# Local-window attention mask moved from a TensorE accumulation to a VectorE add, with maxima and exponentials taken from SBUF

A Trainium2 kernel in raw Bass, reviewed for correctness before it was run.

## The reference

~~~python
import numpy as np
import jax
import jax.numpy as jnp
def _softmax(x, axis=-1):
    return jax.nn.softmax(x, axis=axis)
def _gelu(x):
    return jax.nn.gelu(x, approximate=True)
def _silu(x):
    return jax.nn.silu(x)
def _sigmoid(x):
    return jax.nn.sigmoid(x)
def _layernorm(x, axis=-1, eps=1e-05):
    m = jnp.mean(x, axis=axis, keepdims=True)
    v = jnp.var(x, axis=axis, keepdims=True)
    return (x - m) / jnp.sqrt(v + eps)
def _scatter_add(tgt, idx, src, axis=0):
    return tgt.at[idx].add(src)
def _segment_sum(src, seg, n):
    return jax.ops.segment_sum(src, seg, n)
kernel_name = 'mk_prb_d1_jaxref_r4_b4dbb0'
def setup_inputs(seed: int=0):
    np.random.seed(seed)
    _w = jnp.asarray
    def _L0_attn_setup():
        import jax, jax.numpy as jnp
        import numpy as np
        D_MODEL = 512
        N_HEADS = 16
        N_KV_HEADS = 4
        D_K = D_MODEL // N_HEADS
        N_REP = N_HEADS // N_KV_HEADS
        WINDOW = 128
        RMS_EPS = 1e-08
        ROPE_BASE = 10000.0
        MASK_FILL = -10000.0
        def _rmsnorm(x, w):
            rms = jnp.sqrt(jnp.mean(x * x, axis=-1, keepdims=True) + RMS_EPS)
            return x / rms * w
        def _rope(x, cos, sin):
            B, S, H, dk = x.shape
            xr = x.reshape(B, S, H, dk // 2, 2)
            x1, x2 = (xr[..., 0], xr[..., 1])
            c = cos[None, :, None, :]
            s = sin[None, :, None, :]
            o1 = x1 * c - x2 * s
            o2 = x1 * s + x2 * c
            return jnp.stack([o1, o2], axis=-1).reshape(B, S, H, dk)
        key = jax.random.key(seed)
        ks = jax.random.split(key, 10)
        B, S = (2, 512)
        std = 1.0 / np.sqrt(D_MODEL)
        inp = {'x': jax.random.normal(ks[0], (B, S, D_MODEL), dtype=jnp.float32), 'Wq': jax.random.normal(ks[1], (D_MODEL, D_MODEL), dtype=jnp.float32) * std, 'bq': jnp.zeros((D_MODEL,), dtype=jnp.float32), 'Wk': jax.random.normal(ks[2], (N_KV_HEADS * D_K, D_MODEL), dtype=jnp.float32) * std, 'bk': jnp.zeros((N_KV_HEADS * D_K,), dtype=jnp.float32), 'Wv': jax.random.normal(ks[3], (N_KV_HEADS * D_K, D_MODEL), dtype=jnp.float32) * std, 'bv': jnp.zeros((N_KV_HEADS * D_K,), dtype=jnp.float32), 'Wo': jax.random.normal(ks[4], (D_MODEL, D_MODEL), dtype=jnp.float32) * std, 'bo': jnp.zeros((D_MODEL,), dtype=jnp.float32), 'qn_w': jnp.ones((D_K,), dtype=jnp.float32), 'kn_w': jnp.ones((D_K,), dtype=jnp.float32), 'scale': jnp.asarray(1.0 / np.sqrt(D_K), dtype=jnp.float32)}
        return inp
    _L0_attn_in = _L0_attn_setup()
    def _L0_ffn_setup():
        import jax, jax.numpy as jnp
        import numpy as np
        import math
        N_EMBD = 512
        N_HEAD = 16
        HEAD_DIM = N_EMBD // N_HEAD
        B, T = (2, 512)
        key = jax.random.key(seed)
        k1, k2, k3 = jax.random.split(key, 3)
        x = jax.random.normal(k1, (B, T, N_EMBD), dtype=jnp.float32)
        W_gate = jax.random.normal(k2, (N_HEAD, N_EMBD), dtype=jnp.float32) * 0.02
        W_qkv = jax.random.normal(k3, (3 * N_EMBD, N_EMBD), dtype=jnp.float32) * 0.02
        return {'x': x, 'W_gate': W_gate, 'W_qkv': W_qkv}
    _L0_ffn_in = _L0_ffn_setup()
    _d = {'L0_attn_x': _L0_attn_in['x'], 'L0_attn_Wq': _L0_attn_in['Wq'], 'L0_attn_bq': _L0_attn_in['bq'], 'L0_attn_Wk': _L0_attn_in['Wk'], 'L0_attn_bk': _L0_attn_in['bk'], 'L0_attn_Wv': _L0_attn_in['Wv'], 'L0_attn_bv': _L0_attn_in['bv'], 'L0_attn_Wo': _L0_attn_in['Wo'], 'L0_attn_bo': _L0_attn_in['bo'], 'L0_attn_qn_w': _L0_attn_in['qn_w'], 'L0_attn_kn_w': _L0_attn_in['kn_w'], 'L0_attn_scale': _L0_attn_in['scale'], 'L0_ffn_W_gate': _L0_ffn_in['W_gate'], 'L0_ffn_W_qkv': _L0_ffn_in['W_qkv']}
    _x0 = _d['L0_attn_x']
    _d['L0_attn_x'] = jax.random.normal(jax.random.fold_in(jax.random.key(seed), 1), (2, 1024, 512), dtype=_x0.dtype)
    del _x0
    return _d
def reference(L0_attn_x, L0_attn_Wq, L0_attn_bq, L0_attn_Wk, L0_attn_bk, L0_attn_Wv, L0_attn_bv, L0_attn_Wo, L0_attn_bo, L0_attn_qn_w, L0_attn_kn_w, L0_attn_scale, L0_ffn_W_gate, L0_ffn_W_qkv):
    def _L0_attn_ref(x, Wq, bq, Wk, bk, Wv, bv, Wo, bo, qn_w, kn_w, scale):
        import jax, jax.numpy as jnp
        import numpy as np
        D_MODEL = 512
        N_HEADS = 16
        N_KV_HEADS = 4
        D_K = D_MODEL // N_HEADS
        N_REP = N_HEADS // N_KV_HEADS
        WINDOW = 128
        RMS_EPS = 1e-08
        ROPE_BASE = 10000.0
        MASK_FILL = -10000.0
        def _rmsnorm(x, w):
            rms = jnp.sqrt(jnp.mean(x * x, axis=-1, keepdims=True) + RMS_EPS)
            return x / rms * w
        def _rope(x, cos, sin):
            B, S, H, dk = x.shape
            xr = x.reshape(B, S, H, dk // 2, 2)
            x1, x2 = (xr[..., 0], xr[..., 1])
            c = cos[None, :, None, :]
            s = sin[None, :, None, :]
            o1 = x1 * c - x2 * s
            o2 = x1 * s + x2 * c
            return jnp.stack([o1, o2], axis=-1).reshape(B, S, H, dk)
        B, S, D = x.shape
        q = (x @ Wq.T + bq).reshape(B, S, N_HEADS, D_K)
        k = (x @ Wk.T + bk).reshape(B, S, N_KV_HEADS, D_K)
        v = (x @ Wv.T + bv).reshape(B, S, N_KV_HEADS, D_K)
        q = _rmsnorm(q, qn_w)
        k = _rmsnorm(k, kn_w)
        inv_freq = 1.0 / ROPE_BASE ** (jnp.arange(0, D_K, 2, dtype=jnp.float32) / D_K)
        t = jnp.arange(S, dtype=jnp.float32)
        freqs = t[:, None] * inv_freq[None, :]
        cos, sin = (jnp.cos(freqs), jnp.sin(freqs))
        q = _rope(q, cos, sin)
        k = _rope(k, cos, sin)
        q = q.transpose(0, 2, 1, 3)
        k = k.transpose(0, 2, 1, 3)
        v = v.transpose(0, 2, 1, 3)
        k = jnp.repeat(k, N_REP, axis=1)
        v = jnp.repeat(v, N_REP, axis=1)
        scores = jnp.einsum('bhqd,bhkd->bhqk', q, k) * scale
        idx = jnp.arange(S)
        causal = idx[:, None] < idx[None, :]
        local = jnp.abs(idx[:, None] - idx[None, :]) > WINDOW // 2
        mask = causal | local
        scores = jnp.where(mask[None, None, :, :], MASK_FILL, scores)
        attn = jax.nn.softmax(scores, axis=-1)
        out = jnp.einsum('bhqk,bhkd->bhqd', attn, v)
        out = out.transpose(0, 2, 1, 3).reshape(B, S, D)
        return out @ Wo.T + bo
    def _L0_ffn_ref(x, W_gate, W_qkv):
        import jax, jax.numpy as jnp
        import numpy as np
        import math
        N_EMBD = 512
        N_HEAD = 16
        HEAD_DIM = N_EMBD // N_HEAD
        B, T = (2, 512)
        Bb, Tt, C = x.shape
        H, hd = (N_HEAD, HEAD_DIM)
        gating = jax.nn.softmax(x @ W_gate.T, axis=-1)
        idx = jnp.argmax(gating, axis=-1)
        indicator = jax.nn.one_hot(idx, H, dtype=gating.dtype)
        top1_val = jnp.max(gating, axis=-1, keepdims=True)
        gating_top1 = indicator * top1_val
        qkv = x @ W_qkv.T
        q, k, v = jnp.split(qkv, 3, axis=-1)
        k = k.reshape(Bb, Tt, H, hd)
        v = v.reshape(Bb, Tt, H, hd)
        k_shared = jnp.einsum('bth,bthd->btd', indicator, k)
        v_shared = jnp.einsum('bth,bthd->btd', gating_top1, v)
        q = q.reshape(Bb, Tt, H, hd).transpose(0, 2, 1, 3)
        att = jnp.einsum('bhqd,bkd->bhqk', q, k_shared) * (1.0 / math.sqrt(hd))
        causal = jnp.tril(jnp.ones((Tt, Tt), dtype=bool))
        att = jnp.where(causal[None, None, :, :], att, -jnp.inf)
        att = jax.nn.softmax(att, axis=-1)
        y = jnp.einsum('bhqk,bkd->bhqd', att, v_shared)
        y = y.transpose(0, 2, 1, 3).reshape(Bb, Tt, C)
        return y
    x = L0_attn_x
    xn = _layernorm(x, axis=-1)
    x = x + _L0_attn_ref(xn, L0_attn_Wq, L0_attn_bq, L0_attn_Wk, L0_attn_bk, L0_attn_Wv, L0_attn_bv, L0_attn_Wo, L0_attn_bo, L0_attn_qn_w, L0_attn_kn_w, L0_attn_scale) + _L0_ffn_ref(xn, L0_ffn_W_gate, L0_ffn_W_qkv)
    return x
_drawn_inputs = setup_inputs
def setup_inputs(seed=0):
    import zlib
    import numpy as np
    out = dict(_drawn_inputs(seed))
    spreads = {'L0_attn_bq': (0.0, 0.449),
     'L0_attn_bk': (0.0, 0.679),
     'L0_attn_bv': (0.0, 0.1),
     'L0_attn_bo': (0.0, 0.1),
     'L0_attn_qn_w': (1.0, 0.6),
     'L0_attn_kn_w': (1.0, 0.2)}
    factors = {'L0_ffn_W_gate': 3.505}
    for name, (base, spread) in spreads.items():
        noise = np.random.default_rng([zlib.crc32(name.encode()), seed]).standard_normal(out[name].shape)
        drawn = base * np.exp(spread * noise) if base else spread * noise
        out[name] = jnp.asarray(drawn.astype(out[name].dtype))
    for name, factor in factors.items():
        out[name] = (out[name] * factor).astype(out[name].dtype)
    return out
~~~

## The kernel before

This version passed the check below.

Parts that the change does not touch are left out, as marked.

~~~python
import concourse.bass as bass
import numpy as np
from concourse import mybir
from collections import deque
from contextlib import ExitStack
P = 128
D = 512
KC = D // P
H, HKV, DK = 16, 4, 32
REP = H // HKV
B, S = 2, 1024
TOK = B * S
TILES = TOK // P
PAIR = 2 * P
ROUNDS = TOK // PAIR
HALF = 64
NEG = -1.0e30
LN_EPS, RMS_EPS = 1e-5, 1e-8
HD = H * DK
NH = H + HKV
C_Q, C_KVG, C_FK, C_FV = 0, HD, HD + 2 * HKV * DK + H, 2 * HD + 2 * HKV * DK + H
W_COLS = C_FV + HD
N_QKV = HD + 2 * HKV * DK
KV = 2 * HKV * DK
HALVES = 3 * DK
QUADS, QW = P // DK, P // REP
KEYS = HALF + QW
VW = 64
IT = S // P
HG = HD // P
HQ = H // HG
UNITS_ROUTED = B * HG
MAXIMA = [(i, h, c0) for i in range(IT) for c0 in range(0, (i + 1) * P, 512) for h in range(HQ)]
S_BANKS, ST_BANKS = 4, 3
RING_P_LOC = 3
ROUTED_SCALE = float(DK) ** -0.5
PRODUCTS = [(i, j) for i in range(IT) for j in (i, *range(i))]
RING = 12
PAIR_OF = {}
# ... lines 40 to 42 left out
ENDS_PAIR = list(PAIR_OF)
SUMS = 6
SUMMER = {u: "V" if u == UNITS_ROUTED - 1 else "G" for u in range(UNITS_ROUTED)}
F32, F32R = mybir.dt.float32, mybir.dt.float32r
ALU, ACT, AX = mybir.AluOpType, mybir.ActivationFunctionType, mybir.AxisListType
PIECES = ("kvg", "q", "fk", "fv", "qt", "wo")
COLS = {"q": (C_Q, HD), "kvg": (C_KVG, C_FK - C_KVG), "fk": (C_FK, HD), "fv": (C_FV, HD), "qt": (0, HD), "wo": (0, D)}
UNITS = [("kvg", 0), ("q", 0), ("fk", 0), ("kvg", 1), ("fv", 0), ("qt", 0), ("qt", 1), ("q", 1), ("fk", 1),
         ("fv", 1), ("qt", 2), ("qt", 3)]
LAST_UNITS = [("kvg", 0), ("q", 0), ("fk", 0), ("kvg", 1), ("q", 1), ("fk", 1), ("fv", 0), ("fv", 1), ("qt", 0),
              ("qt", 1), ("qt", 2), ("qt", 3)]
LAST_UNIT = UNITS[-1]
FIRST_UNITS = UNITS
LAST_TILE = (ROUNDS - 1, 1)
EARLY_SCORES = (2, 2)
LAST_CHUNKS = [(ROUNDS - 1, 2), (ROUNDS - 1, 3)]
HOP = 0.2
SLACK = 0.6
VALUES_AT_ONCE = 4
Q_LANDS = 6.0
ROOM = 0.1
TURN = 0.15
PART = IT // 2
FIRST_LANDS = 11.0
MAX_EVERY = 3.0
RAWS = 4
X_LANDS = 6.0
# ... lines 70 to 127 left out
def make_plan():
# ... lines 129 to 270 left out
    def attend(m, a):
# ... lines 272 to 275 left out
        yield 0.45, [("A", 0.6)]
        p.take("tp1", ("k_t", m, a), ("k_t_r", (m, a)))
        do("k_t", m, a)
        p.turned.add((m, a))
        yield 0.12, [("A", 0.3)]
        if (m, a) == (0, 0):
            do("masks")
            yield 0, [("A", 1.2)]
            make_pieces(len(PIECES))
        while not win_ready(*range(HKV)) or m and (m - 1, a) not in p.transposed or pieces_made[0] < len(PIECES):
            yield None
        for g in range(HKV):
            p.take(("win", g), ("scores", m, a, g), ("p_exp", (m, a, g)))
            win_free[g] = None
        do("scores", m, a)
        yield 1.6, []
        do("maxima", m, a)
        yield 0, [("V", 1.75)]
        do("weights", m, a)
        def exps_end(end):
            win_free[:] = [end - 1.1 * (HKV - 1 - g) + HOP for g in range(HKV)]
        yield 0, [("A", 4.4)], exps_end
        do("sums", m, a)
        yield 0, [("V", 2.0)]
        do("scaled", m, a)
        do("res_bias", m, a)
        yield 0, [("G", 2.9)], lambda end: p.busy(end, ("G", 1.3))
        yield 0, [("", SLACK)]
        for quad in range(QUADS):
            while not win_ready(quad):
                yield None
            win_free[quad] = None
            p.take(("win", quad), ("p_t", m, a, quad), ("p_t_r", (m, a, quad)))
            do("p_t", m, a, quad)
# ... lines 310 to 560 left out
class Mark:
    def __init__(self, sem, at):
        self.sem, self.at, self.count = sem, at, 0
    def did(self, key=None, inc=1):
        self.count += inc
        self.at[key] = self.count
# ... lines 567 to 570 left out
        return self.sem, self.count
class Lane:
    def __init__(self, engine):
        self.engine, self.seen = engine, {}
    def wait_ge(self, sem, value):
        if self.seen.get(sem.name, 0) < value:
            self.seen[sem.name] = value
            self.engine.wait_ge(sem, value)
MARKS = (
    "x_in xn_r ln_seq ln_b_r ln_v_r ln_y_r rms_v_r rms_m_r seq "
    "xt_mm xt_hi xt_lo gemm_mm gemm_read kv_r sq_r rms_r rope_ab rope_sum rope_r "
    "g_sum_r g_top_r picked_fk picked_fv fk_hi fk_lo fk_dup fv_out qt_hi q_stored0 q_stored1 q_last0 q_last1 fk_mm fk_out "
    "v_pad v_out0 v_out1 v_in0 v_in1 q_t_mm q_t_r k_t_mm k_t_r s_mm s_max p_exp masks l_sum l_rec p_r pt_mm "
    "p_t_r pv_mm at_hi at_lo wo_mm res_bias res_r res_in0 res_in1 res_stored0 res_stored1 "
    "q_in00 q_in01 q_in02 q_in03 q_in10 q_in11 q_in12 q_in13 "
    "r_in0 r_in1 rs_mm rs_max r_hi r_lo r_mm r_t r_row r_row_lo rst_mm rp_exp rp_diag rp_pair rp_pair_v rpv rsum ro_r ro_mm ro_rec "
    " ro_norm ro_out ro_out_v stored0 stored1 masked first_in first_mm first_max raw_used raw_in0 raw_in1 raw_in2 raw_in3 w_hi ident_in bias_in rope_in mask_in bias_o_in filled tables warmed"
).split()
def mixed_attention_kernel(nc, counts, x, w_tok, w_qt, w_o, b_qkv, b_o, w_norm, scale, rope, ident, mask, rows, rank,
                           out):
    plan = make_plan()
    top = ExitStack()
    def sb(ctx, name, shape, dt=F32):
        return ctx.enter_context(nc.sbuf_tensor(name, shape, dt))
    def pb(ctx, name, shape):
        return ctx.enter_context(nc.psum_tensor(name, shape, F32))
    M = {name: Mark(top.enter_context(nc.semaphore(name)), counts.setdefault(name, {})) for name in MARKS}
    def freed(room, step):
        event = plan.turn[room, step]
        return M[event[0]].of(event[1]) if event else None
    q_parts = nc.dram_tensor("q_parts", (2, DK, TILES, H, P), F32, kind="Internal").ap()
    v_rows = nc.dram_tensor("v_rows", (B, HALF + S, HKV * DK), F32, kind="Internal").ap()
    partial = nc.dram_tensor("partial", (TOK, D), F32, kind="Internal").ap()
    idt = sb(top, "idt", [P, P])
    k_stack = sb(top, "k_stack", [P, TOK], F32R)
    v_all = sb(top, "v_all", [P, TILES, VW])
    one = ExitStack()
    w_tok_p = [sb(one, f"w_tok{n}", [P, KC, W_COLS], F32R) for n in range(2)]
    w_qt_p = [sb(one, f"w_qt{n}", [P, KC, HD], F32R) for n in range(2)]
    w_o_p = [sb(one, f"w_o{n}", [P, KC, D], F32R) for n in range(2)]
    cos_t = sb(one, "cos_t", [P, S // P, 2, DK])
    sin_t = sb(one, "sin_t", [P, S // P, 2, DK])
    bias = sb(one, "bias", [P, N_QKV])
    bias_o = sb(one, "bias_o", [P, D])
    rank_t = sb(one, "rank_t", [P, H])
    l_mask = sb(one, "l_mask", [P, 2, QUADS * KEYS], F32R)
    l_rows = sb(one, "l_rows", [P, REP, QW], F32R)
    k_t = sb(one, "k_t", [P, HALF + S])
    q_t = sb(one, "q_t", [P, 2, QUADS, REP, QW])
    v_win = [[sb(one, f"v_win0{a}", [P, QUADS, HKV * DK]) for a in range(2)]]
    l_max, l_sum, l_rec = (sb(one, n, [P, 2, H]) for n in ("l_max", "l_sum", "l_rec"))
    x_ln = sb(one, "x_ln", [P, 2, D])
    stats = sb(one, "stats", [P, 2, 6])
    moments = sb(one, "moments", [P, 2, 2])
    ln_v, ln_y, ln_t, ln_b = (sb(one, n, [P, 2]) for n in ("ln_v", "ln_y", "ln_t", "ln_b"))
    minus_half = sb(one, "minus_half", [P, 1])
    xt = [[sb(one, f"xt{n}{r}", [P, KC, PAIR], F32R) for n in range(2)] for r in range(2)]
    qt = [sb(one, f"qt{n}", [P, 2, PAIR], F32R) for n in range(2)]
    qkv = [sb(one, f"qkv{a}", [P, N_QKV]) for a in range(2)]
# ... lines 630 to 637 left out
    g_max, g_sum, g_top, g_rank = (sb(one, n, [P, 2]) for n in ("g_max", "g_sum", "g_top", "g_rank"))
    warm = sb(one, "warm", [P, 1])
    q_first = sb(one, "q_first", [P, HQ, P], F32R)
    diagonal = sb(one, "diagonal", [P, 512])
    r_first = sb(one, "r_first", [P, IT, HQ])
    g_exp, g_score = (sb(one, n, [P, 2, H]) for n in ("g_exp", "g_score"))
    over = ExitStack()
    raw = [sb(over, f"raw{n}", [P, KC, (COLS["kvg"][1], HD, HD, HD)[n]]) for n in range(RAWS)]
    rope_t = sb(over, "rope_t", [P, S // P, 2, DK])
    norm_w = sb(over, "norm_w", [P, 2, 2, DK])
    scale_t = sb(over, "scale_t", [P, 1])
    mask_t = sb(over, "mask_t", [P, 2, QUADS * KEYS])
    rows_t = sb(over, "rows_t", [P, REP, QW])
    over.close()
    v_win += [[sb(one, f"v_win1{a}", [P, QUADS, HKV * DK]) for a in range(2)]]
    x_res = sb(one, "x_res", [P, 4, D])
    p_loc = [sb(one, f"p_loc{a}", [P, HKV, QUADS, KEYS]) for a in range(2)]
    p_loc_t = [sb(one, f"p_loc_t{n}", [P, HKV, P]) for n in range(QUADS)]
    attn_t = [sb(one, f"attn_t{n}", [P, KC, P], F32R) for n in range(2)]
    psum1 = ExitStack()
    gemm = [pb(psum1, f"gemm{n}", [P, 512]) for n in range(2)]
    tp1 = pb(psum1, "tp1", [P, 4, P])
    win = pb(psum1, "win", [P, HKV, 512])
    av = pb(psum1, "av", [P, QUADS, REP, QW])
    first_scores = av[:, :, :, :].rearrange("p a b c -> p (a b c)")
# ... lines 663 to 666 left out
    class Room:
        def __init__(self, tensor):
# ... lines 669 to 672 left out
            self.used = 0
        def piece(self, *dims, rows=P):
            size = int(np.prod(dims))
            part = self.flat[0:rows, self.used:self.used + size]
# ... lines 677 to 708 left out
    DST = {"kvg": w_tok_p, "q": w_tok_p, "fk": w_tok_p, "fv": w_tok_p, "qt": w_qt_p, "wo": w_o_p}
    SRC = {"kvg": w_tok, "q": w_tok, "fk": w_tok, "fv": w_tok, "qt": w_qt, "wo": w_o}
# ... lines 711 to 730 left out
    def tensor_program(e):
        lane = Lane(e)
        for step, *key in plan.steps:
# ... lines 734 to 743 left out
            elif step == "gemm":
# ... lines 745 to 755 left out
                else:
                    tile = (0, 1 if kind == "qt" else a)
                    if kc == 0:
                        lane.wait_ge(*M["w_hi"].of(piece))
                        lane.wait_ge(*M["xt_hi"].of(tile))
                    if kc == 1:
                        lane.wait_ge(*M["xt_lo"].of(tile))
                    if kc == 2:
                        lane.wait_ge(*M["raw_used"].of(piece))
# ... lines 765 to 776 left out
            elif step == "q_t":
# ... lines 778 to 781 left out
                for c in range(REP):
                    i = e.transpose(tp1[:, c, :], qkv[a][:, c * P:(c + 1) * P], idt[:, :])
                i.then_inc(*M["q_t_mm"].did((m, a)))
            elif step == "k_t":
                m, a = key
                if free := freed("tp1", ("k_t", m, a)):
                    lane.wait_ge(*free)
                e.transpose(tp1[:, 0, :], qkv[a][:, HD:HD + P], idt[:, :]).then_inc(*M["k_t_mm"].did((m, a)))
            elif step == "fk_stack":
                m, = key
                lane.wait_ge(*M["fk_lo"].of((m, 1)))
                lane.wait_ge(*M["fk_dup"].of((m, 1)))
                if free := freed("tp1", ("fk_stack", m)):
                    lane.wait_ge(*free)
                for a in range(2):
                    i = e.transpose(tp1[0:HALVES, a, :], fk_stack[a][:, 0:HALVES], idt[:, :])
                i.then_inc(*M["fk_mm"].did(m))
            elif step == "scores":
                m, a = key
                b, i = divmod(2 * m + a, IT)
                lane.wait_ge(*M["q_t_r"].of((m, a)))
                lane.wait_ge(*M["k_t_r"].of((m, a)))
                if i == 0:
                    lane.wait_ge(*M["filled"].of("all"))
                    lane.wait_ge(*M["masks"].of("all"))
                for g in range(HKV):
                    if free := freed(("win", g), ("scores", m, a, g)):
                        lane.wait_ge(*free)
                for quad in range(QUADS):
                    k0 = i * P + quad * QW
                    for g in range(HKV):
                        d = slice(g * DK, (g + 1) * DK)
                        mm = e.matmul(win[:, g, quad * KEYS:(quad + 1) * KEYS],
                                      q_t[d, a, quad, :, :].rearrange("p h q -> p (h q)"), k_t[d, k0:k0 + KEYS],
                                      start=True, stop=False)
                    for g in range(HKV):
                        d, keys = slice(g * DK, (g + 1) * DK), slice(quad * KEYS, (quad + 1) * KEYS)
                        mm = e.matmul(win[:, g, keys], l_rows[d, :, :].rearrange("p h q -> p (h q)"),
                                      l_mask[d, int(i > 0), keys], start=False, stop=True)
                mm.then_inc(*M["s_mm"].did((m, a)))
            elif step == "p_t":
                m, a, quad = key
                lane.wait_ge(*M["p_r"].of((m, a)))
                if free := freed(("win", quad), ("p_t", m, a, quad)):
                    lane.wait_ge(*free)
                for g in range(HKV):
                    i = e.transpose(win[0:KEYS, quad, g * P:(g + 1) * P], p_loc[a][:, g, quad, :], idt[:, :])
                i.then_inc(*M["pt_mm"].did((m, a, quad)))
            elif step == "values":
                m, a = key
                lane.wait_ge(*M["p_t_r"].of((m, a, QUADS - 1)))
                lane.wait_ge(*M[f"v_in{a}"].of(m))
                if free := freed("av", ("values", m, a)):
                    lane.wait_ge(*free)
                for quad in range(QUADS):
                    for g in range(HKV):
                        d = slice(g * DK, (g + 1) * DK)
                        mm = e.matmul(av[d, quad, :, :], v_win[m % 2][a][0:KEYS, quad, d], p_loc_t[quad][0:KEYS, g, :],
                                      start=True, stop=True)
                mm.then_inc(*M["pv_mm"].did((m, a)))
            elif step == "project":
                m, a, kc = key
# ... lines 844 to 855 left out
            elif step == "first_max":
# ... lines 857 to 863 left out
                e.matmul(first_scores[:, 0:cols], q_first[0:HALVES, h, :], k_stack[0:HALVES, c0:c0 + cols], start=True,
                         stop=True).then_inc(*M["first_mm"].did(t))
            elif step == "row_scores":
                u, hg, b, t = key
# ... lines 868 to 940 left out
    def vector_program(e):
        lane = Lane(e)
        seq, ln_seq = M["seq"], M["ln_seq"]
        for step, *key in plan.steps:
# ... lines 945 to 1003 left out
            elif step == "picked":
                n, kind, a = key
                g = gemm[plan.turn["bank", ("gemm", n, kind, a)]]
                lane.wait_ge(*M["gemm_mm"].of((n, kind, a)))
                lane.wait_ge(*seq.of(("rank", n, a)))
                if a or n:
                    before = (n, 0) if a else (n - 1, 1)
# ... lines 1011 to 1021 left out
                e.tensor_reduce(chosen[kind, a], picked[kind][:, :].rearrange("p (d h) -> p d h", h=H), AX.X,
                                ALU.add).then_inc(*M[f"picked_{kind}"].did((n, a)))
            elif step == "fk_lo":
                n, a = key
# ... lines 1026 to 1028 left out
                e.tensor_reduce(dst[:, 2 * DK:3 * DK], chosen_and_minus_hi, AX.X,
                                ALU.add).then_inc(*M["fk_lo"].did((n, a)))
            elif step == "q_biased":
                n, a = key
                g = gemm[plan.turn["bank", ("gemm", n, "q", a)]]
                lane.wait_ge(*M["gemm_mm"].of((n, "q", a)))
                if n:
                    lane.wait_ge(*M["q_t_mm"].of((n - 1, a)))
                e.tensor_tensor(qkv[a][:, 0:HD], g[:, :], bias[:, 0:HD], ALU.add).then_inc(
                    *M["gemm_read"].did((n, "q", a)))
            elif step == "q_rms":
                n, a = key
                lane.wait_ge(*M["sq_r"].of((n, a)))
                if n or a:
                    lane.wait_ge(*M["rms_m_r"].of(tile_before(n, a)))
                e.tensor_reduce(rms_t[:, :], rope_sq[:, :, :], AX.X, ALU.add).then_inc(*M["rms_v_r"].did((n, a)))
            elif step == "qt":
                n, c = key
                g = gemm[plan.turn["bank", ("gemm", n, "qt", c)]]
                lane.wait_ge(*M["qt_hi"].of((n, c)))
                e.tensor_tensor(qt_of(1, n, c), qt_of(0, n, c).bitcast(F32), g[:, 0:PAIR],
                                ALU.subtract).then_inc(*M["gemm_read"].did((n, "qt", c)))
            elif step == "maxima":
                m, a = key
                lane.wait_ge(*M["s_mm"].of((m, a)))
                if m:
                    lane.wait_ge(*M["p_exp"].of((m - 1, a, HKV - 1)))
                e.tensor_reduce(l_max[:, a, :].rearrange("p (g s) -> p g s", g=HKV),
                                win[:, :, 0:QUADS * KEYS].rearrange("p g (s k) -> p g s k", s=QUADS), AX.X, ALU.max,
                                negate=True).then_inc(*M["s_max"].did((m, a)))
            elif step == "sums":
                m, a = key
                lane.wait_ge(*M["p_exp"].of((m, a, HKV - 1)))
                if m:
                    lane.wait_ge(*M["p_r"].of((m - 1, a)))
                e.tensor_reduce(l_sum[:, a, :], p_loc[a][:, :, :, :].rearrange("p g s k -> p (g s) k"), AX.X,
                                ALU.add).then_inc(*M["l_sum"].did((m, a)))
                lane.wait_ge(*M["l_sum"].of((m, a)))
                e.reciprocal(l_rec[:, a, :], l_sum[:, a, :]).then_inc(*M["l_rec"].did((m, a)))
            elif step == "attn":
                m, a = key
# ... lines 1070 to 1073 left out
            elif step == "project" and key[2] == KC - 1:
# ... lines 1075 to 1077 left out
                lane.wait_ge(*M["res_bias"].of((m, a)))
                e.tensor_tensor(x_res[:, room(m, a), :], g[:, :], x_res[:, room(m, a), :], ALU.add).then_inc(*M["res_r"].did((m, a)))
            elif step == "first_max":
                t, = key
# ... lines 1082 to 1085 left out
                if c0 + cols < (i + 1) * P:
                    e.tensor_reduce(dst, first_scores[:, 0:cols], AX.X, ALU.max).then_inc(*M["first_max"].did(t))
                    continue
                if t == 0:
# ... lines 1090 to 1093 left out
                e.tensor_tensor_reduce(
                    out=first_scores[:, 0:cols], in0=first_scores[:, 0:cols], in1=diagonal[:, 512 - cols:512],
                    scale=1.0, scalar=dst if c0 else NEG, op0=ALU.add, op1=ALU.max, accum_out=dst).then_inc(
                        *M["first_max"].did(t))
            elif step == "row_scores":
# ... lines 1099 to 1125 left out
            elif step == "key_scores":
# ... lines 1127 to 1129 left out
                if k in PAIR_OF and SUMMER[u] == "V":
# ... lines 1131 to 1137 left out
                    e.tensor_tensor(p_sum[n % SUMS][:, :, :], p_t[(k - 1) % RING][:, :, :], p[:, :, :],
                                    ALU.add).then_inc(*M["rp_pair_v"].did((u, k)))
            elif step == "finish":
                u, hg, b, i = key
# ... lines 1142 to 1149 left out
                if i or u:
                    lane.wait_ge(*M["ro_norm"].of((u, i - 1) if i else (u - 1, IT - 1)))
                e.reciprocal(o_rec[:, :], sums[:, :, 0]).then_inc(*M["ro_rec"].did((u, i)))
                lane.wait_ge(*M["ro_rec"].of((u, i)))
                e.tensor_tensor(rows.rearrange("p (h d) -> p h d", h=HQ), values,
                                o_rec[:, :].unsqueeze(2).to_broadcast([P, HQ, DK]), ALU.mult).then_inc(
                                    *M["ro_norm"].did((u, i)))
                if i % PART == PART - 1 and SUMMER[u] == "V":
# ... lines 1158 to 1160 left out
                    e.tensor_tensor(out_sb[b][:, rows, :], out_sb[b][:, rows, :], res[b][:, rows, :],
                                    ALU.add).then_inc(*M["ro_out_v"].did((u, i)))
    def scalar_program(e):
        lane = Lane(e)
        e.dma_start(idt[:, :], ident).then_inc(*M["ident_in"].did("all", inc=16))
        e.dma_start(rope_t[:, :, :, :], rope.rearrange("(t p) a d -> p t a d", p=P)).then_inc(
            *M["rope_in"].did(inc=16))
        for dst, src in ((rank_t, rank), (bias, b_qkv)):
            e.dma_start(dst[:, :], src.to_broadcast(dst.shape)).then_inc(*M["bias_in"].did("all", inc=16))
        for dst, src in ((norm_w[:, :, :, :].rearrange("p a b d -> p (a b d)"), w_norm), (scale_t[:, :], scale)):
            e.dma_start(dst, src.to_broadcast(dst.shape)).then_inc(*M["rope_in"].did("all", inc=16))
        lane.wait_ge(*M["filled"].of("half"))
        e.activation(warm[:, :], minus_half[:, :], ACT.Exp).then_inc(*M["warmed"].did())
        for step, *key in plan.steps:
            if step == "w_hi":
                n, = key
                c0, cols = COLS[PIECES[n]]
                lane.wait_ge(*M[f"raw_in{raw_of(n)}"].of(n))
                e.activation(DST[PIECES[n]][0][:, :, c0:c0 + cols], raw[raw_of(n)][:, :, 0:cols], ACT.Copy).then_inc(
                    *M["w_hi"].did(n))
            elif step == "masks":
                lane.wait_ge(*M["mask_in"].of("all"))
                e.activation(l_mask[:, :, :], mask_t[:, :, :], ACT.Copy).then_inc(*M["masks"].did())
                e.activation(l_rows[:, :, :], rows_t[:, :, :], ACT.Copy).then_inc(*M["masks"].did("all"))
            elif step == "x_norm":
                n, a = key
                lane.wait_ge(*M["ln_b_r"].of(n))
                e.activation(x_ln[:, a, :], x_ln[:, a, :], ACT.Identity, bias=ln_b[:, a:a + 1],
                             scale=ln_y[:, a:a + 1]).then_inc(*M["xn_r"].did((n, a)))
            elif step == "x_t":
                n, a = key
                if n >= 2:
                    lane.wait_ge(*M["gemm_mm"].of((n - 2, *LAST_UNIT)))
                lane.wait_ge(*M["xt_mm"].of((n, a)))
                e.activation(xt[n % 2][0][:, :, a * P:(a + 1) * P], tp1[:, :, :], ACT.Copy).then_inc(
                    *M["xt_hi"].did((n, a)))
            elif step == "gate_sum":
                n, a = key
                lane.wait_ge(*M["gemm_read"].of((n, "kvg", a)))
                if n:
                    lane.wait_ge(*M["g_top_r"].of((n - 1, a)))
                e.activation(g_exp[:, a, :], g_exp[:, a, :], ACT.Exp, accum_out=g_sum[:, a:a + 1]).then_inc(
                    *M["g_sum_r"].did((n, a)))
            elif step == "fv_out":
# ... lines 1205 to 1209 left out
                e.activation(v_all[:, 2 * n + a:2 * n + a + 1, 0:DK], chosen["fv", a].unsqueeze(1), ACT.Copy,
                             scale=g_top[:, a:a + 1]).then_inc(*M["fv_out"].did((n, a)))
            elif step == "fk_hi":
                n, a = key
                dst = fk_stack[a]
                lane.wait_ge(*M["picked_fk"].of((n, a)))
                if n:
                    lane.wait_ge(*M["fk_mm"].of(n - 1))
                e.activation(dst[:, 0:DK].bitcast(F32R), chosen["fk", a], ACT.Copy).then_inc(*M["fk_hi"].did((n, a)))
                e.activation(dst[:, DK:2 * DK].bitcast(F32R), chosen["fk", a], ACT.Copy, scale=-1.0).then_inc(
                    *M["fk_dup"].did((n, a)))
            elif step == "q_square":
# ... lines 1222 to 1228 left out
            elif step == "qt":
# ... lines 1230 to 1236 left out
                lane.wait_ge(*M["gemm_mm"].of((n, "qt", c)))
                e.activation(qt_of(0, n, c), g[:, 0:PAIR], ACT.Copy).then_inc(*M["qt_hi"].did((n, c)))
            elif step == "q_t":
                m, a = key
                lane.wait_ge(*M["q_t_mm"].of((m, a)))
                if m:
                    lane.wait_ge(*M["s_mm"].of((m - 1, a)))
                e.activation(q_t[:, a, :, :, :].rearrange("p s h q -> p h s q"),
                             tp1[:, :, :].rearrange("p h (s q) -> p h s q", s=QUADS), ACT.Copy).then_inc(
                                 *M["q_t_r"].did((m, a)))
            elif step == "k_t":
                m, a = key
                b, i = divmod(2 * m + a, IT)
                lane.wait_ge(*M["k_t_mm"].of((m, a)))
                e.activation(k_t[:, HALF + i * P:HALF + (i + 1) * P], tp1[:, 0, :], ACT.Copy).then_inc(
                    *M["k_t_r"].did((m, a)))
            elif step == "fk_stack":
                m, = key
                lane.wait_ge(*M["fk_mm"].of(m))
                e.activation(k_stack[0:HALVES, 2 * m * P:2 * m * P + PAIR].rearrange("p (a t) -> p a t", a=2),
                             tp1[0:HALVES, 0:2, :], ACT.Copy).then_inc(*M["fk_out"].did(m))
            elif step == "weights":
                m, a = key
                lane.wait_ge(*M["s_max"].of((m, a)))
                if m:
                    lane.wait_ge(*M["pt_mm"].of((m - 1, a, QUADS - 1)))
                for g in range(HKV):
                    for quad in range(QUADS):
                        n = g * QUADS + quad
                        i = e.activation(p_loc[a][:, g, quad, :], win[:, g, quad * KEYS:(quad + 1) * KEYS], ACT.Exp,
                                         bias=l_max[:, a, n:n + 1])
                    i.then_inc(*M["p_exp"].did((m, a, g)))
            elif step == "p_t":
                m, a, quad = key
                lane.wait_ge(*M["pt_mm"].of((m, a, quad)))
                if m or a:
                    lane.wait_ge(*M["pv_mm"].of(tile_before(m, a)))
                e.activation(p_loc_t[quad][0:KEYS, :, :].rearrange("p g q -> p (g q)"), win[0:KEYS, quad, :],
                             ACT.Copy).then_inc(*M["p_t_r"].did((m, a, quad)))
            elif step == "attn":
                m, a = key
                lane.wait_ge(*M["pv_mm"].of((m, a)))
                if m or a:
                    lane.wait_ge(*M["wo_mm"].of(tile_before(m, a)))
                e.activation(attn_t[0][:, :, :].rearrange("p h (s q) -> p s h q", s=QUADS), av[:, :, :, :],
                             ACT.Copy).then_inc(*M["at_hi"].did((m, a)))
            elif step == "max_in_rows":
                u, b = key
                hi = r_max_t[:, 0, :]
                lane.wait_ge(*M["r_mm"].of(u))
                if u:
                    lane.wait_ge(*M["r_row"].of(u - 1))
                e.activation(hi.bitcast(F32R), max_rows(u), ACT.Copy, scale=-1.0).then_inc(*M["r_t"].did(u))
                lane.wait_ge(*M["r_t"].of(u))
                if u >= 2:
                    lane.wait_ge(*M["rst_mm"].of((u - 2, len(PRODUCTS) - 1)))
                e.dma_start(row_of(b, 0), hi.bitcast(F32)).then_inc(*M["r_row"].did(u, inc=16))
            elif step == "key_scores":
                u, b, k = key
                lane.wait_ge(*M["rst_mm"].of((u, k)))
                if u == 0 and k < RING:
                    if k < 2 * RING_P_LOC:
                        lane.wait_ge(*M["p_t_r"].of((*last_tile, QUADS - 1)))
                    elif k < 2 * RING_P_LOC + QUADS:
                        lane.wait_ge(*M["pv_mm"].of(last_tile))
                    else:
                        lane.wait_ge(*M["gemm_read"].of((ROUNDS - 1, *LAST_UNIT)))
                if k >= RING or u:
# ... lines 1305 to 1307 left out
                    lane.wait_ge(*(paired(w, done) if done in PAIR_OF else M["rsum"].of((w, done))))
                e.activation(p_t[k % RING][:, :, :], st_ps[k % ST_BANKS][:, :, :], ACT.Exp, scale=ROUTED_SCALE).then_inc(
                    *M["rp_exp"].did((u, k)))
            elif step == "row_done":
# ... lines 1312 to 1325 left out
    def gpsimd_program(e):
# ... lines 1327 to 1330 left out
        for step, *key in plan.steps:
# ... lines 1332 to 1417 left out
            elif step == "routed_rooms":
                lane.wait_ge(*M["xt_mm"].of(last_tile))
                e.memset(causal[:, :], 0.0).then_inc(*M["masked"].did())
                lane.wait_ge(*M["masked"].now())
                e.nop(nofuse=True)
                e.affine_select(out=causal[:, S - P:S], in_=causal[:, S - P:S], compare_op=ALU.is_ge, fill=NEG,
                                base=0, pattern=[[-1, P]], channel_multiplier=1).then_inc(*M["masked"].did("all"))
            elif step == "key_scores":
                u, b, k = key
# ... lines 1427 to 1434 left out
                elif k in PAIR_OF and SUMMER[u] == "G":
# ... lines 1436 to 1444 left out
                    e.tensor_tensor(p_sum[n % SUMS][:, :, :], p_t[(k - 1) % RING][:, :, :], p[:, :, :],
                                    ALU.add).then_inc(*M["rp_pair"].did((u, k)))
            elif step == "finish":
                u, hg, b, i = key
                if i % PART == PART - 1 and SUMMER[u] == "G":
# ... lines 1450 to 1452 left out
                    e.tensor_tensor(out_sb[b][:, rows, :], out_sb[b][:, rows, :], res[b][:, rows, :],
                                    ALU.add).then_inc(*M["ro_out"].did((u, i)))
    def sync_program(e):
        lane = Lane(e)
        for step, *key in plan.steps:
            if step == "w_load":
                n, = key
                c0, cols = COLS[PIECES[n]]
                if n >= RAWS:
                    lane.wait_ge(*M["raw_used"].of(n - RAWS + 1))
                e.dma_start(raw[raw_of(n)][:, :, 0:cols],
                            SRC[PIECES[n]][:, c0:c0 + cols].rearrange("(k p) c -> p k c", p=P)).then_inc(
                                *M[f"raw_in{raw_of(n)}"].did(n, inc=16))
            elif step == "late_constants":
                e.dma_start(mask_t[:, :, :], mask).then_inc(*M["mask_in"].did(inc=16))
                e.dma_start(rows_t[:, :, :].rearrange("p h q -> p (h q)"), rows).then_inc(
                    *M["mask_in"].did("all", inc=16))
                e.dma_start(bias_o[:, :], b_o.to_broadcast(bias_o.shape)).then_inc(
                    *M["bias_o_in"].did("all", inc=16))
            elif step == "x_load":
                n, = key
                if n:
                    lane.wait_ge(*M["xt_mm"].of((n - 1, 1)))
                e.dma_start(x_ln[:, :, :], x[n * PAIR:(n + 1) * PAIR, :].rearrange("(a p) c -> p a c", p=P)).then_inc(
                    *M["x_in"].did(n, inc=16))
            elif step == "qt":
                n, c = key
                lane.wait_ge(*M["gemm_read"].of((n, "qt", c)))
                e.nop(nofuse=True)
# ... lines 1482 to 1486 left out
            elif step == "res_load":
# ... lines 1488 to 1490 left out
                elif m == 0:
                    lane.wait_ge(*M["raw_used"].of(len(PIECES) - 1))
                    lane.wait_ge(*M["tables"].of("all"))
                    lane.wait_ge(*M["masks"].of("all"))
                e.dma_start(x_res[:, room(m, a), :], x[m * PAIR + a * P:m * PAIR + (a + 1) * P, :]).then_inc(
                    *M[f"res_in{a}"].did(m, inc=16))
            elif step == "v_out":
                n, a = key
                b, i = divmod(2 * n + a, IT)
                if (n, a) == (0, 0):
                    lane.wait_ge(*M["filled"].of("pad"))
                    for s in range(B):
                        e.dma_start(v_rows[s, 0:HALF, :], k_t[:, 0:HALF]).then_inc(*M["v_pad"].did("all", inc=16))
                lane.wait_ge(*M["kv_r"].of((n, a)))
                e.dma_start(v_rows[b, HALF + i * P:HALF + (i + 1) * P, :], qkv[a][:, NH * DK:N_QKV]).then_inc(
                    *M[f"v_out{a}"].did(n, inc=16))
            elif step == "v_in":
                m, a = key
                b, i = divmod(2 * m + a, IT)
                if (m, a) == (0, 0):
                    lane.wait_ge(*M["v_pad"].of("all"))
                lane.wait_ge(*M[f"v_out{a}"].of(m))
                if m or a:
# ... lines 1514 to 1589 left out
def local_mask():
# ... lines 1591 to 1594 left out
    return np.tile(np.where(both, 0.0, NEG).astype(np.float32).reshape(QW, 2, QUADS * KEYS), (REP, 1, 1))
# ... lines 1596 to 1600 left out
def kernel(**inputs):
# ... lines 1602 to 1616 left out
    arrays = {
        "x": a["L0_attn_x"].reshape(TOK, D),
        "w_tok": np.concatenate([wq, wk, a["L0_attn_Wv"], a["L0_ffn_W_gate"], by_column(fk),
                                 by_column(fv)], 0).T,
        "w_qt": fq.T,
        "w_o": by_rep(a["L0_attn_Wo"].T),
        "b_qkv": np.concatenate([by_rep(heads(a["L0_attn_bq"])), heads(a["L0_attn_bk"]), a["L0_attn_bv"]])[None, :],
        "b_o": a["L0_attn_bo"][None, :],
        "w_norm": np.concatenate([qn[even_first], kn[even_first], qn[odd_first], kn[odd_first]])[None, :],
        "scale": a["L0_attn_scale"].reshape(1, 1),
        "rope": rope_table(),
        "ident": np.eye(P, dtype=np.float32),
        "mask": local_mask(),
        "rows": np.tile(np.eye(QW, dtype=np.float32), (HKV, REP)),
        "rank": (H - np.arange(H, dtype=np.float32))[None, :],
    }
    arrays = {k: np.ascontiguousarray(v) for k, v in arrays.items()}
    counts = {}
    for _ in range(2):
        nc = bacc.Bacc("TRN2", target_bir_lowering=False, num_devices=1)
        args = [nc.dram_tensor(k, v.shape, mybir.dt.from_np(v.dtype), kind="ExternalInput").ap()
                for k, v in arrays.items()]
        out = nc.dram_tensor("out", (TOK, D), F32, kind="ExternalOutput").ap()
        mixed_attention_kernel(nc, counts, *args, out)
    r = run_bass_kernel_spmd(nc, [arrays], core_ids=[0])
    return r.results[0]["out"].reshape(B, S, D)
~~~

## The change

The change stops adding the window mask to the local scores through a second set of matmuls. VectorE instead adds an SBUF mask to the PSUM scores and writes the result straight into `p_loc`. The row maxima and the exponentials then work on `p_loc` in place, so the four `win` banks are released after one VectorE pass instead of after sixteen exponentials. The helper operand `rows`, with its tiles, load and copy, is removed.

~~~diff
--- before.py
+++ after.py
@@ -284,18 +284,20 @@
             make_pieces(len(PIECES))
         while not win_ready(*range(HKV)) or m and (m - 1, a) not in p.transposed or pieces_made[0] < len(PIECES):
             yield None
         for g in range(HKV):
-            p.take(("win", g), ("scores", m, a, g), ("p_exp", (m, a, g)))
+            p.take(("win", g), ("scores", m, a, g), ("masked_s", (m, a)))
             win_free[g] = None
         do("scores", m, a)
-        yield 1.6, []
+        yield 1.0, []
+        do("masked", m, a)
+        def masked_end(end):
+            win_free[:] = [end + HOP] * HKV
+        yield 0, [("V", 1.65)], masked_end
         do("maxima", m, a)
         yield 0, [("V", 1.75)]
         do("weights", m, a)
-        def exps_end(end):
-            win_free[:] = [end - 1.1 * (HKV - 1 - g) + HOP for g in range(HKV)]
-        yield 0, [("A", 4.4)], exps_end
+        yield 0, [("A", 4.0)]
         do("sums", m, a)
         yield 0, [("V", 2.0)]
         do("scaled", m, a)
         do("res_bias", m, a)
@@ -579,15 +581,15 @@
 MARKS = (
     "x_in xn_r ln_seq ln_b_r ln_v_r ln_y_r rms_v_r rms_m_r seq "
     "xt_mm xt_hi xt_lo gemm_mm gemm_read kv_r sq_r rms_r rope_ab rope_sum rope_r "
     "g_sum_r g_top_r picked_fk picked_fv fk_hi fk_lo fk_dup fv_out qt_hi q_stored0 q_stored1 q_last0 q_last1 fk_mm fk_out "
-    "v_pad v_out0 v_out1 v_in0 v_in1 q_t_mm q_t_r k_t_mm k_t_r s_mm s_max p_exp masks l_sum l_rec p_r pt_mm "
+    "v_pad v_out0 v_out1 v_in0 v_in1 q_t_mm q_t_r k_t_mm k_t_r s_mm masked_s s_max p_exp masks l_sum l_rec p_r pt_mm "
     "p_t_r pv_mm at_hi at_lo wo_mm res_bias res_r res_in0 res_in1 res_stored0 res_stored1 "
     "q_in00 q_in01 q_in02 q_in03 q_in10 q_in11 q_in12 q_in13 "
     "r_in0 r_in1 rs_mm rs_max r_hi r_lo r_mm r_t r_row r_row_lo rst_mm rp_exp rp_diag rp_pair rp_pair_v rpv rsum ro_r ro_mm ro_rec "
     " ro_norm ro_out ro_out_v stored0 stored1 masked first_in first_mm first_max raw_used raw_in0 raw_in1 raw_in2 raw_in3 w_hi ident_in bias_in rope_in mask_in bias_o_in filled tables warmed"
 ).split()
-def mixed_attention_kernel(nc, counts, x, w_tok, w_qt, w_o, b_qkv, b_o, w_norm, scale, rope, ident, mask, rows, rank,
+def mixed_attention_kernel(nc, counts, x, w_tok, w_qt, w_o, b_qkv, b_o, w_norm, scale, rope, ident, mask, rank,
                            out):
     plan = make_plan()
     top = ExitStack()
     def sb(ctx, name, shape, dt=F32):
@@ -612,10 +614,9 @@
     sin_t = sb(one, "sin_t", [P, S // P, 2, DK])
     bias = sb(one, "bias", [P, N_QKV])
     bias_o = sb(one, "bias_o", [P, D])
     rank_t = sb(one, "rank_t", [P, H])
-    l_mask = sb(one, "l_mask", [P, 2, QUADS * KEYS], F32R)
-    l_rows = sb(one, "l_rows", [P, REP, QW], F32R)
+    l_mask = sb(one, "l_mask", [P, 2, QUADS * KEYS])
     k_t = sb(one, "k_t", [P, HALF + S])
     q_t = sb(one, "q_t", [P, 2, QUADS, REP, QW])
     v_win = [[sb(one, f"v_win0{a}", [P, QUADS, HKV * DK]) for a in range(2)]]
     l_max, l_sum, l_rec = (sb(one, n, [P, 2, H]) for n in ("l_max", "l_sum", "l_rec"))
@@ -646,9 +647,8 @@
     rope_t = sb(over, "rope_t", [P, S // P, 2, DK])
     norm_w = sb(over, "norm_w", [P, 2, 2, DK])
     scale_t = sb(over, "scale_t", [P, 1])
     mask_t = sb(over, "mask_t", [P, 2, QUADS * KEYS])
-    rows_t = sb(over, "rows_t", [P, REP, QW])
     over.close()
     v_win += [[sb(one, f"v_win1{a}", [P, QUADS, HKV * DK]) for a in range(2)]]
     x_res = sb(one, "x_res", [P, 4, D])
     p_loc = [sb(one, f"p_loc{a}", [P, HKV, QUADS, KEYS]) for a in range(2)]
@@ -802,9 +802,8 @@
                 lane.wait_ge(*M["q_t_r"].of((m, a)))
                 lane.wait_ge(*M["k_t_r"].of((m, a)))
                 if i == 0:
                     lane.wait_ge(*M["filled"].of("all"))
-                    lane.wait_ge(*M["masks"].of("all"))
                 for g in range(HKV):
                     if free := freed(("win", g), ("scores", m, a, g)):
                         lane.wait_ge(*free)
                 for quad in range(QUADS):
@@ -812,13 +811,9 @@
                     for g in range(HKV):
                         d = slice(g * DK, (g + 1) * DK)
                         mm = e.matmul(win[:, g, quad * KEYS:(quad + 1) * KEYS],
                                       q_t[d, a, quad, :, :].rearrange("p h q -> p (h q)"), k_t[d, k0:k0 + KEYS],
-                                      start=True, stop=False)
-                    for g in range(HKV):
-                        d, keys = slice(g * DK, (g + 1) * DK), slice(quad * KEYS, (quad + 1) * KEYS)
-                        mm = e.matmul(win[:, g, keys], l_rows[d, :, :].rearrange("p h q -> p (h q)"),
-                                      l_mask[d, int(i > 0), keys], start=False, stop=True)
+                                      start=True, stop=True)
                 mm.then_inc(*M["s_mm"].did((m, a)))
             elif step == "p_t":
                 m, a, quad = key
                 lane.wait_ge(*M["p_r"].of((m, a)))
@@ -1047,15 +1042,23 @@
                 g = gemm[plan.turn["bank", ("gemm", n, "qt", c)]]
                 lane.wait_ge(*M["qt_hi"].of((n, c)))
                 e.tensor_tensor(qt_of(1, n, c), qt_of(0, n, c).bitcast(F32), g[:, 0:PAIR],
                                 ALU.subtract).then_inc(*M["gemm_read"].did((n, "qt", c)))
+            elif step == "masked":
+                m, a = key
+                lane.wait_ge(*M["s_mm"].of((m, a)))
+                lane.wait_ge(*M["masks"].of("all"))
+                if m:
+                    lane.wait_ge(*M["pt_mm"].of((m - 1, a, QUADS - 1)))
+                seen = l_mask[:, int((2 * m + a) % IT > 0), :].unsqueeze(1).to_broadcast([P, HKV, QUADS * KEYS])
+                e.tensor_tensor(p_loc[a][:, :, :, :].rearrange("p g s k -> p g (s k)"), win[:, :, 0:QUADS * KEYS], seen,
+                                ALU.add).then_inc(*M["masked_s"].did((m, a)))
             elif step == "maxima":
                 m, a = key
-                lane.wait_ge(*M["s_mm"].of((m, a)))
+                lane.wait_ge(*M["masked_s"].of((m, a)))
                 if m:
                     lane.wait_ge(*M["p_exp"].of((m - 1, a, HKV - 1)))
-                e.tensor_reduce(l_max[:, a, :].rearrange("p (g s) -> p g s", g=HKV),
-                                win[:, :, 0:QUADS * KEYS].rearrange("p g (s k) -> p g s k", s=QUADS), AX.X, ALU.max,
+                e.tensor_reduce(l_max[:, a, :], p_loc[a][:, :, :, :].rearrange("p g s k -> p (g s) k"), AX.X, ALU.max,
                                 negate=True).then_inc(*M["s_max"].did((m, a)))
             elif step == "sums":
                 m, a = key
                 lane.wait_ge(*M["p_exp"].of((m, a, HKV - 1)))
@@ -1179,10 +1182,9 @@
                 e.activation(DST[PIECES[n]][0][:, :, c0:c0 + cols], raw[raw_of(n)][:, :, 0:cols], ACT.Copy).then_inc(
                     *M["w_hi"].did(n))
             elif step == "masks":
                 lane.wait_ge(*M["mask_in"].of("all"))
-                e.activation(l_mask[:, :, :], mask_t[:, :, :], ACT.Copy).then_inc(*M["masks"].did())
-                e.activation(l_rows[:, :, :], rows_t[:, :, :], ACT.Copy).then_inc(*M["masks"].did("all"))
+                e.activation(l_mask[:, :, :], mask_t[:, :, :], ACT.Copy).then_inc(*M["masks"].did("all"))
             elif step == "x_norm":
                 n, a = key
                 lane.wait_ge(*M["ln_b_r"].of(n))
                 e.activation(x_ln[:, a, :], x_ln[:, a, :], ACT.Identity, bias=ln_b[:, a:a + 1],
@@ -1257,14 +1259,12 @@
                              tp1[0:HALVES, 0:2, :], ACT.Copy).then_inc(*M["fk_out"].did(m))
             elif step == "weights":
                 m, a = key
                 lane.wait_ge(*M["s_max"].of((m, a)))
-                if m:
-                    lane.wait_ge(*M["pt_mm"].of((m - 1, a, QUADS - 1)))
                 for g in range(HKV):
                     for quad in range(QUADS):
                         n = g * QUADS + quad
-                        i = e.activation(p_loc[a][:, g, quad, :], win[:, g, quad * KEYS:(quad + 1) * KEYS], ACT.Exp,
+                        i = e.activation(p_loc[a][:, g, quad, :], p_loc[a][:, g, quad, :], ACT.Exp,
                                          bias=l_max[:, a, n:n + 1])
                     i.then_inc(*M["p_exp"].did((m, a, g)))
             elif step == "p_t":
                 m, a, quad = key
@@ -1463,11 +1463,9 @@
                 e.dma_start(raw[raw_of(n)][:, :, 0:cols],
                             SRC[PIECES[n]][:, c0:c0 + cols].rearrange("(k p) c -> p k c", p=P)).then_inc(
                                 *M[f"raw_in{raw_of(n)}"].did(n, inc=16))
             elif step == "late_constants":
-                e.dma_start(mask_t[:, :, :], mask).then_inc(*M["mask_in"].did(inc=16))
-                e.dma_start(rows_t[:, :, :].rearrange("p h q -> p (h q)"), rows).then_inc(
-                    *M["mask_in"].did("all", inc=16))
+                e.dma_start(mask_t[:, :, :], mask).then_inc(*M["mask_in"].did("all", inc=16))
                 e.dma_start(bias_o[:, :], b_o.to_broadcast(bias_o.shape)).then_inc(
                     *M["bias_o_in"].did("all", inc=16))
             elif step == "x_load":
                 n, = key
@@ -1626,9 +1624,8 @@
         "scale": a["L0_attn_scale"].reshape(1, 1),
         "rope": rope_table(),
         "ident": np.eye(P, dtype=np.float32),
         "mask": local_mask(),
-        "rows": np.tile(np.eye(QW, dtype=np.float32), (HKV, REP)),
         "rank": (H - np.arange(H, dtype=np.float32))[None, :],
     }
     arrays = {k: np.ascontiguousarray(v) for k, v in arrays.items()}
     counts = {}
~~~

## The check

The check is the build for the chip, then a run in the instruction-level simulator with its race detector on. The run must end, and the outputs must be finite and agree with the reference within bounds. The ways it can end:

A. it passes
B. a data race: two accesses to the same memory (SBUF, PSUM or DRAM) that nothing orders, a PSUM bank conflict among them
C. a semaphore race: a wait that different increments can meet, or an increment or clear that is not ordered with a wait and can change what the wait sees
D. deadlock or hang: instructions wait on each other for ever, whether the build finds the cycle, the simulator stops, or the run times out
E. NaN or inf turns up in an output or on the way
F. wrong values: finite, but they differ from the reference by more than the check allows
G. a read of memory that was never written or still holds another tile's data, or an access out of bounds
H. the build refuses the kernel: no space, an operand or instruction that the hardware rules do not allow, or a check of the builder such as low-precision accumulation
I. the chip stops the program with an error

## The review, before the run

**`win` (PSUM, four banks).** PE writes it in `scores`. The only reader of those scores is now `masked`, behind `lane.wait_ge(*M["s_mm"].of((m, a)))`. The release event is `("masked_s", (m, a))`. VectorE alone increments that mark, once per tile under the same key, and the name is in `MARKS`. The next taker, either `p_t` or the other tile's `scores`, waits for it through `freed`. Planned `win_free` stays None until `masked_end`, so no step can take the room before `masked` is in the plan. ScalarE no longer reads these banks in `weights`, so no bank conflict appears.

**PSUM groups.** Each matmul is now `start=True, stop=True` on its own 96 columns. A later start in the same bank clears bits, not data (the Trainium skill, "PSUM — Partial Sum Buffer"), and nothing accumulates. Four quads × 96 = 384 columns are written and exactly 0:384 are read. Row group g still goes to bank g alone.

**`p_loc` over trips.** The chain is `masked` (V), `maxima` (V), `weights` (ScalarE), `sums` (V), `scaled`, then `p_t` (PE).
- `maxima` waits for `masked_s`, `weights` for `s_max`, and `sums` for `p_exp` of the last group.
- The old wait on `pt_mm` of `(m - 1, a, QUADS - 1)` moved from `weights` to `masked`, which is now the first writer.
- `scores` is planned only once `(m - 1, a)` is in `p.transposed`, so that wait points backward in the plan and cannot deadlock.
- `l_max` still waits for the previous `p_exp`.

**Counts.**
- `masks` drops from 2 increments to 1, with key "all" at 1. VectorE and `res_load` wait on that key.
- `mask_in` drops from 32 to 16 with "all" on the only DMA.
- `masked_s` reaches 16 over the tiles.
- `MARKS` holds about 115 names, under the 256 on the core, of which some are reserved.

**Mask layout.** The old product was Σ_j rows[32g+j, 32h+q]·l_mask[32g+j], which is the mask row for q. `local_mask` tiles 32 rows four times, so partition 32h+q holds that same row. The output partition order is `(h q)` and the columns are `quad*KEYS + k`, so the add matches. The `i > 0` index is kept as `(2 * m + a) % IT > 0`. The order of `l_max`, `(g s)`, matches `n = g * QUADS + quad`.

**Numerics.** Unmasked scores get +0. Masked ones sit near -1e30, so exp gives 0. Every query keeps at least its own key. `l_mask` is now F32, and it no longer feeds a matmul.

**Build.** The add has one PSUM operand, and all operands start at partition 0. The broadcast form has precedent in `finish`. The input dictionary and the signature both drop `rows` in the same position.

**Least trusted place: the overlay.** `p_loc` reuses memory of the closed `over` stack.
- Bytes from the region's start: raw0 0–4352, raw1 to 12544, raw2 to 20736. The new tensors are `v_win1` to 4096, `x_res` to 12288, `p_loc[0]` to 18432.
- So `p_loc[0]` covers the tail of raw1 (`qt`) and most of raw2, whose last piece is `wo`.
- The first writer used to be ScalarE behind `s_max`. It is now VectorE, whose visible waits are `s_mm` and `masks`. Neither names `raw_used`.
- The low-part pass that reads raw is not shown. In the old code ScalarE had no `raw_used` wait before `weights`, so it was likely safe because that pass runs on VectorE ahead of `maxima`. For the pieces ahead of `wo`, the `pieces_made` condition before `scores` supports that reading.
- If so, the new write follows that read in one in-order queue. ScalarE's `w_hi` read is ordered through the low pass, which needs the high part.
- What remains is a same-engine write after read with no named wait. Elsewhere the author does guard such cases, as with `ro_norm` before `o_rec`. Other VectorE waits probably fall between the two, but they are not visible.
- `p_loc[1]` is safe: `maxima` of tile (0, 0) waits for `masked_s` first.

**`mask_t` under `p_loc_t` and `attn_t`.** The dropped PE wait on `masks` is replaced by VectorE's wait, which precedes `s_max` and so every later writer.

Chances: A 0.71, B 0.14, C 0.02, D 0.04, E 0.01, F 0.03, G 0.02, H 0.02, I 0.01.

Forecast: A.

## The result

The version passed the check. It also gave the right result on a Trainium2 chip.

## Why

**`win` banks.** PE fills them with scores, and `masked` on VectorE is now the only reader of those scores shown; the ScalarE copy in `p_t` reads the transposes that PE puts in these banks later. `masked` starts behind `lane.wait_ge(*M["s_mm"].of((m, a)))`. The release is `p.take(("win", g), ("scores", m, a, g), ("masked_s", (m, a)))`, and the next PE taker waits on that event through `freed`.

This early release is right only because `maxima` and `weights` both now read `p_loc[a]`. Had the input of `weights` stayed `win[:, g, ...]` with the new release, PE could have overwritten banks that ScalarE was still reading, or collided with it.

**PSUM accumulation.** The second set of matmuls is gone and the first now has `stop=True`. Each matmul owns 96 columns of bank g. The four quads cover columns 0 to 383, which is exactly what `masked` reads.

**`masked` to `maxima`.** Both run on VectorE, and `maxima` reads what `masked` wrote. The wait that protects it is `lane.wait_ge(*M["masked_s"].of((m, a)))`. Keeping the old `s_mm` wait there would have emitted nothing, because `Lane` drops a value already seen and `masked` has just waited for it. The Trainium skill, "VectorE: DVE Perf Modes", reports stale reads for same-engine dependences without a semaphore.

**`p_loc[a]` over trips.** `masked` is now the first writer of the trip, and the `pt_mm` wait of `(m - 1, a, QUADS - 1)` moved to it. Those transposes wait for `p_r`, whose increment is not shown; the plan puts `scaled` after `sums`, and if `p_r` marks that step, all earlier uses are covered. The plan puts `scores` of `(m, a)` after `(m - 1, a)` is in `p.transposed`, so the wait points back in the plan. Left in `weights`, it would have come after the overwrite. PE order through `s_mm` might still have covered that; this was not run.

**Mask.** `masks` now has one increment with key "all", and `mask_in` has one DMA with key "all". PE's wait on `masks` is replaced by VectorE's. Without it, `masked` could have read `l_mask` before ScalarE wrote it.

The rows fit: output partition 32h+q needs mask row q, and `local_mask` tiles 32 rows `REP` times. The old product picked the same row through the identity in `rows`. An allowed score gains 0, and a masked one sits at about -1e30 and gives exp 0. The order of `l_max` remains `g * QUADS + quad`.

**The overlay.** By the declared sizes, `p_loc[0]` takes bytes 12288 to 18432 of the reused region, over the end of raw1 and most of raw2. The old first writer there was ScalarE, behind `s_max`; the new one is VectorE.

For m = 0 the old `maxima` waited only for `s_mm`, and `masked` waits for that as well. Ordering that reached the old write through `s_mm`, or through VectorE waits that still precede `masked` in the changed plan, therefore stands before the new one. What is lost is the cover that `s_max` gave for VectorE's own earlier reads, and the waits that ScalarE had already passed in its own program order, which in the code shown means those in `w_hi` and `masks`. The place after `masks` is restored by name. The place after `w_hi` presumably comes through the low-part pass.

The race detector accepted the result, and so did the run on the chip. The evidence does not settle which line orders that pass against `masked`, because the pass is not shown.

## On a chip

The check counts an unordered PSUM bank conflict among its data races and reported none. On a chip the fault would be two engines on one PSUM bank and quadrant at once, which the Trainium skill, "PSUM — Partial Sum Buffer", says is not arbitrated: the run completes with an error status. In the code the `masked_s` release and the `s_mm` wait keep PE and VectorE apart on `win`, and this version also gave the right result on a Trainium2 chip.

## The review in hindsight

The forecast was right. The deciding steps were tracing the release of `win` to `masked_s` and seeing that ScalarE "no longer reads these banks in `weights`". Following the `pt_mm` wait to the new first writer of `p_loc` closed the other main path.

The overlay was correctly named as the least trusted place, and the byte offsets there agree with the declared sizes.

One step is weaker than it reads. "`p_loc[1]` is safe: `maxima` of tile (0, 0) waits for `masked_s` first" holds only under the same assumption made for `p_loc[0]`, that the low-part pass runs on VectorE. A sharper argument was available: compare the waits of the old `maxima` with those of `masked`. In the code shown, and so far as the plan keeps its other VectorE steps ahead of `masked`, that leaves the waits that ScalarE had already passed and the cover that `s_max` gave for VectorE's own earlier reads as what the move lost, which narrows the doubt to `w_hi`, `masks` and the low-part pass.

## What to carry to other kernels

When the first write of a buffer moves to another engine, list the waits that the old writer's engine had already passed in its own program order and check that each item is now a wait or reaches the new engine through one. Move the buffer's reuse wait to the new first writer, and before moving a bank's release earlier, check that every reader after the new release point has been moved off the bank. When one VectorE step is split in two and the second reads what the first wrote, give the second a wait on the first's own mark or an explicit drain, since a wait on an older mark may already be satisfied.
